# A change to a kernel

A Trainium2 kernel in raw Bass. Each change is traced through the code before it is run; then its result is given, and at the end why.

## The inputs

From the reference program:

~~~python
kernel_name = 'mk_conv_seq_d2_conv_nchw256_r2_99af2b'
~~~

The reference program's inputs, by name, type and shape:

~~~text
x: float32 [16, 128, 32, 32]
L0_conv_conv_w: float32 [128, 128]
L0_conv_bn_gamma: float32 [128]
L0_conv_bn_beta: float32 [128]
L0_conv_convW_w: float32 [128, 256, 3, 3]
L0_conv_convW_b: float32 [128]
L0_conv_bnW_gamma: float32 [128]
L0_conv_bnW_beta: float32 [128]
L1_conv_W: float32 [128, 128]
L1_conv_b: float32 [128]
~~~

## The kernel

This version passes the check below. Lines that stand in the diff are not repeated here, as marked.

~~~python
# ... lines 1 to 7 stand in the diff
    ACT = mybir.ActivationFunctionType
    IMAGES, CH, H, W = x.shape
    PIX = H * W
    HALF = PIX // 2
    BANDS = 4
    BAND = PIX // BANDS
    BANK = 512
    BH, BW = H // 2, W // 2
    TAPS = 9
    PITCH = W + 1
    SPLIT = (H + 2) * PITCH + 1
    COLS = H * PITCH + 1
    ROWS = H + 1
    EPS = 1e-5
# ... lines 22 to 27 stand in the diff
    with ctx:
        def sb(name, shape, dt=fp32):
            return ctx.enter_context(nc.sbuf_tensor(name, shape, dt))
        def sem(name):
            return ctx.enter_context(nc.semaphore(name))
        def at(ap, off, dims):
            return bass.AP(ap.tensor, ap.offset + off, [list(ap.ap[0])] + [list(d) for d in dims])
        y = sb("y", [CH, (IMAGES * ROWS + 1) * W])
        z = sb("z", [CH, IMAGES, PIX])
        x_hi = [sb(f"x_hi{k}", [CH, SPLIT], fp32r) for k in range(2)]
        x_lo = [sb(f"x_lo{k}", [CH, SPLIT], fp32r) for k in range(2)]
        r_hi = [sb(f"r_hi{k}", [CH, SPLIT], fp32r) for k in range(2)]
        r_lo = [sb(f"r_lo{k}", [CH, SPLIT], fp32r) for k in range(2)]
        w3_hi = sb("w3_hi", [CH, 2 * TAPS * CH], fp32r)
# ... lines 42 to 63 stand in the diff
        w2_in = sem("w2_in")
# ... lines 65 to 78 stand in the diff
        bands_normed = sem("bands_normed")
        r_made = sem("r_made")
        x_hi_set = sem("x_hi_set")
        r_hi_set = sem("r_hi_set")
        x_split = sem("x_split")
# ... lines 84 to 93 stand in the diff
        out_sent = sem("out_sent")
        def slot(n):
            return y[:, bass.ds(n * (ROWS * W) + W, PIX)]
        def zslot(n):
            return z[:, n, :] if isinstance(n, int) else z[:, bass.ds(n, 1), :].rearrange("p a q -> p (a q)")
        def inner(t):
            return at(t[:, :], PITCH + 1, [[PITCH, H], [1, W]])
        def rows(ap):
# ... lines 102 to 112 stand in the diff
                    sp.wait_ge(x_in[k], g * 16)
                    n = g * XQ + k
                    sp.dma_start(slot(n), x_img[:, bass.ds(n, 1), :]).then_inc(x_in[k], 16)
            with sp.Fori(0, IMAGES) as n:
                sp.wait_ge(out_ready, n + 1)
                sp.dma_start(out_img[:, bass.ds(n, 1), :], slot(n)).then_inc(out_sent, 16)
# ... lines 119 to 209 stand in the diff
                    ins = nc.scalar.activation(zb[:, b * BAND:(b + 1) * BAND], zb[:, b * BAND:(b + 1) * BAND],
                                               ACT.Relu, bias=bn1[:, 5, b:b + 1], scale=bn1[:, 4, b:b + 1])
                ins.then_inc(bands_normed, 1)
            def split_r(n, k):
# ... lines 214 to 246 stand in the diff
            def after(base, back=0):
                dve.wait_ge(dve_done, base + (count[0] - back))
# ... lines 249 to 307 stand in the diff
            after(0)
            V.tensor_scalar(bn1[:, 0, :], mv1[:, :, 1], EPS, None, ALU.add).then_inc(var1_ready, 1)
            def newton(out_r, t, v, s):
                chain(out_r, s, op=V.reciprocal)
                chain(t, out_r, out_r, ALU.mult, op=V.tensor_tensor)
                chain(t, t, v, ALU.mult, op=V.tensor_tensor)
                chain(t, t, -0.5, 1.5, ALU.mult, ALU.add, op=V.tensor_scalar)
                chain(out_r, out_r, t, ALU.mult, op=V.tensor_tensor)
            dve.wait_ge(var1_ready, 1)
            dve.wait_ge(sd1_ready, 1)
            newton(bn1[:, 2, :], bn1[:, 3, :], bn1[:, 0, :], bn1[:, 1, :])
            chain(bn1[:, 4, :], bn1[:, 2, :], g1, 0.5, ALU.mult, ALU.mult, op=V.tensor_scalar)
# ... lines 320 to 385 stand in the diff
                step(V.tensor_tensor(p1, pair(col_mid, 0), pair(col_mid, 1), ALU.min))
                after(base, 1)
                step(V.tensor_tensor(p2, pair(col_mid, 0), pair(col_mid, 1), ALU.max))
                after(base)
# ... lines 390 to 446 stand in the diff
    from concourse.bass_utils import run_bass_kernel_spmd
    nc = bacc.Bacc("TRN2", target_bir_lowering=False, num_devices=1)
    w3 = np.asarray(inputs["L0_conv_convW_w"])
    o, i = w3.shape[:2]
    half = i // 2
    w3_t = w3.reshape(o, 2, half, 9).transpose(2, 1, 3, 0).reshape(half, 18, o)
    arrays = {
        "x": inputs["x"],
        "w1_t": np.asarray(inputs["L0_conv_conv_w"]).T,
        "gamma1": inputs["L0_conv_bn_gamma"],
        "beta1": inputs["L0_conv_bn_beta"],
        "w3_t": w3_t,
# ... lines 459 to 465 stand in the diff
    arrays = {k: np.ascontiguousarray(v) for k, v in arrays.items()}
    aps = [nc.dram_tensor(k, v.shape, mybir.dt.from_np(v.dtype), kind="ExternalInput").ap() for k, v in arrays.items()]
    shape = arrays["x"].shape
    out = nc.dram_tensor("out", shape, mybir.dt.float32, kind="ExternalOutput").ap()
    wavelet_conv_median_kernel(nc, *aps, out)
    r = run_bass_kernel_spmd(nc, [arrays], core_ids=[0])
    return r.results[0]["out"]
~~~

## The check

Each version is built for the chip and then run in the instruction-level simulator with its race detector on. The run must end, and the outputs must be finite and agree with the reference within bounds. A version can fail by a data race, a semaphore race, a deadlock, NaN or inf, wrong values, a read of memory that it has not written, or a refusal by the build. The simulator fills memory that was never written with NaN and refuses most reads of bytes that still belong to an earlier tile.

## Change 1, to the kernel above

~~~diff
--- before.py
+++ after.py
@@ -1,7 +1,7 @@
 import concourse.bass as bass
 from concourse import mybir
 from contextlib import ExitStack
-def wavelet_conv_median_kernel(nc, x, w1_t, gamma1, beta1, w3_t, bias3, gamma3, beta3, gamma3_row, w2_t, bias2, out):
+def wavelet_conv_median_kernel(nc, x, w1_t, gamma1, beta1, w3_t, bias3, gamma3, beta3, w2_t, bias2, out):
     fp32 = mybir.dt.float32
     fp32r = mybir.dt.float32r
     ALU = mybir.AluOpType
@@ -22,6 +22,8 @@
     LOW = -1.0e30
     XQ = 4
     PAIRS = IMAGES // 2
+    LEAD = 4
+    ACT_SHARE = 3
     x_img = x.rearrange("n c h w -> c n (h w)")
     out_img = out.rearrange("n c h w -> c n (h w)")
     ctx = ExitStack()
@@ -42,22 +44,26 @@
         w3_lo = sb("w3_lo", [CH, 2 * TAPS * CH], fp32r)
         w1 = sb("w1", [CH, CH])
         w2 = sb("w2", [CH, CH])
-        scratch = sb("scratch", [CH, 2 * PIX + 3 * COLS])
-        tmp1 = scratch[:, 0:PIX]
-        tmp2 = scratch[:, PIX:2 * PIX]
-        col_lo, col_mid, col_hi = (scratch[:, 2 * PIX + k * COLS:2 * PIX + (k + 1) * COLS] for k in range(3))
-        w3_raw = scratch[:, 2 * PIX:2 * PIX + 2 * TAPS * CH]
-        sgn_row = scratch[:, 2 * PIX + 2 * TAPS * CH:2 * PIX + 2 * TAPS * CH + CH]
+        sorted_cols = sb("sorted_cols", [CH, 3 * COLS])
+        col_lo, col_mid, col_hi = (sorted_cols[:, k * COLS:(k + 1) * COLS] for k in range(3))
+        row_pairs = [sorted_cols[:, k * PIX:(k + 1) * PIX] for k in range(2)]
+        odd_rows = [sorted_cols[:, 2 * PIX + k * HALF:2 * PIX + (k + 1) * HALF] for k in range(2)]
+        W3_SLOTS = -(-2 * TAPS * CH // PIX)
+        w3_raw = at(z[:, IMAGES - W3_SLOTS, :], 0, [[1, 2 * TAPS * CH]])
+        syn = sb("syn", [CH, PIX])
         vec = sb("vec", [CH, 6])
         g1, b1, cb3, g3, b3, cb2 = (vec[:, k:k + 1] for k in range(6))
         stats1 = sb("stats1", [CH, BANDS, PAIRS, 6])
-        stats3 = sb("stats3", [CH, 2 * IMAGES, 6])
         mv1 = sb("mv1", [CH, BANDS, 2])
-        mv3 = sb("mv3", [CH, 2])
         bn1 = sb("bn1", [CH, 6, BANDS])
+        y_sum = sb("y_sum", [CH, IMAGES + 1])
+        y_sq = sb("y_sq", [CH, IMAGES + 1])
+        neg_shift = sb("neg_shift", [CH, 1])
+        sgn = sb("sgn", [CH, 1])
         bn3 = sb("bn3", [CH, 12])
-        conv_ps = ctx.enter_context(nc.psum_tensor("conv_ps", [CH, 2, 2, BANK], fp32))
-        one_ps = ctx.enter_context(nc.psum_tensor("one_ps", [CH, 2, 2, BANK], fp32))
+        conv_ps = ctx.enter_context(nc.psum_tensor("conv_ps", [CH, 2, PIX], fp32))
+        one_ps = ctx.enter_context(nc.psum_tensor("one_ps", [CH, 2, PIX], fp32))
+        tmp1, tmp2 = one_ps[:, 0, :], one_ps[:, 1, :]
         x_in = [sem(f"x_in{k}") for k in range(XQ)]
         vec_in = sem("vec_in")
         w1_in = sem("w1_in")
@@ -65,14 +71,17 @@
         w3_in = sem("w3_in")
         pads_set = sem("pads_set")
         w1_halved = sem("w1_halved")
-        bands_split = sem("bands_split")
         z_made = sem("z_made")
-        z_kept = sem("z_kept")
+        odd_kept = sem("odd_kept")
+        rows_split = sem("rows_split")
+        bands_made = sem("bands_made")
         dve_done = sem("dve_done")
+        pool_passed = sem("pool_passed")
         act_passed = sem("act_passed")
-        w3_signed = sem("w3_signed")
+        syn_half = sem("syn_half")
         w3_hi_set = sem("w3_hi_set")
         w3_ready = sem("w3_ready")
+        sgn_ready = sem("sgn_ready")
         var1_ready = sem("var1_ready")
         sd1_ready = sem("sd1_ready")
         bn1_ready = sem("bn1_ready")
@@ -84,10 +93,14 @@
         r_split = sem("r_split")
         conv_done = sem("conv_done")
         y_kept = sem("y_kept")
+        shift_set = sem("shift_set")
+        squares_summed = sem("squares_summed")
+        med_made = sem("med_made")
         var3_ready = sem("var3_ready")
         sd3_ready = sem("sd3_ready")
         bn3_ready = sem("bn3_ready")
         med_normed = sem("med_normed")
+        x1_made = sem("x1_made")
         med_ready = sem("med_ready")
         mix_done = sem("mix_done")
         out_ready = sem("out_ready")
@@ -102,11 +115,16 @@
             return ap.rearrange("p (h w) -> p h w", w=W)
         def fl(t):
             return t.bitcast(fp32)
+        def even_rows(ap):
+            return at(ap, 0, [[2 * W, BH], [1, W]])
+        def other_rows(ap):
+            return at(ap, W, [[2 * W, BH], [1, W]])
         block = ctx.enter_context(nc.Block())
         @block.sync
         def _(sp):
+            sp.dma_start(slot(0), x_img[:, 0, :]).then_inc(x_in[0], 16)
             sp.dma_start(w1[:, :], w1_t).then_inc(w1_in, 16)
-            for n in range(XQ):
+            for n in range(1, XQ):
                 sp.dma_start(slot(n), x_img[:, n, :]).then_inc(x_in[n], 16)
             with sp.Fori(1, IMAGES // XQ) as g:
                 for k in range(XQ):
@@ -119,91 +137,162 @@
             sp.wait_ge(out_sent, 16 * IMAGES)
         @block.gpsimd
         def _(pool):
+            G = nc.gpsimd
+            def passed(s, value):
+                pool.wait_ge(s, value)
+                pool.sem_inc(pool_passed, 1)
             for t in x_hi + x_lo + r_hi + r_lo:
                 f = fl(t[:, :])
-                nc.gpsimd.memset(f[:, 0:PITCH + 1], 0.0)
-                nc.gpsimd.memset(at(f, 2 * PITCH, [[PITCH, H - 1]]), 0.0)
-                nc.gpsimd.memset(f[:, (H + 1) * PITCH:SPLIT], 0.0)
-            nc.gpsimd.memset(at(y[:, :], 0, [[ROWS * W, IMAGES + 1], [1, W]]), LOW).then_inc(pads_set, 1)
+                G.memset(f[:, 0:PITCH + 1], 0.0)
+                G.memset(at(f, 2 * PITCH, [[PITCH, H - 1]]), 0.0)
+                G.memset(f[:, (H + 1) * PITCH:SPLIT], 0.0)
+            G.memset(at(y[:, :], 0, [[ROWS * W, IMAGES + 1], [1, W]]), LOW).then_inc(pads_set, 1)
+            def analyse_columns(n, k):
+                passed(rows_split, n + 1)
+                even = at(row_pairs[k], 0, [[HALF, 2], [2, BAND]])
+                odd = at(row_pairs[k], 1, [[HALF, 2], [2, BAND]])
+                G.tensor_tensor(at(zslot(n), 0, [[BAND, 2], [1, BAND]]), even, odd, ALU.add)
+                G.tensor_tensor(at(zslot(n), HALF, [[BAND, 2], [1, BAND]]), even, odd, ALU.subtract).then_inc(bands_made, 1)
+            for n in range(4):
+                analyse_columns(n, n % 2)
+            pool.wait_ge(w3_ready, 2)
+            with pool.Fori(2, PAIRS) as p:
+                for k in range(2):
+                    analyse_columns(p * 2 + k, k)
+            def prepare(n, k):
+                passed(bands_normed, n + 1)
+                zb = zslot(n)
+                a_h = at(zb, 0, [[BAND, 2], [1, BAND]])
+                v_d = at(zb, HALF, [[BAND, 2], [1, BAND]])
+                G.tensor_tensor(at(syn[:, :], 0, [[HALF, 2], [2, BAND]]), a_h, v_d, ALU.add)
+                G.tensor_tensor(at(syn[:, :], 1, [[HALF, 2], [2, BAND]]), a_h, v_d, ALU.subtract).then_inc(syn_half, 1)
+                passed(syn_half, n - 1)
+                low, high = rows(syn[:, 0:HALF]), rows(syn[:, HALF:PIX])
+                G.tensor_tensor(even_rows(zb), low, high, ALU.add)
+                G.tensor_tensor(other_rows(zb), low, high, ALU.subtract).then_inc(r_made, 1)
+                passed(x_hi_set, n + 1)
+                G.tensor_tensor(inner(x_lo[k]), rows(slot(n)), fl(inner(x_hi[k])), ALU.subtract).then_inc(x_split, 1)
+                passed(r_hi_set, n + 1)
+                G.tensor_tensor(inner(r_lo[k]), rows(zslot(n)), fl(inner(r_hi[k])), ALU.subtract).then_inc(r_split, 1)
+            pool.wait_ge(r_made, 2)
+            pool.wait_ge(x_split, 2)
+            pool.wait_ge(r_split, 2)
+            with pool.Fori(1, PAIRS) as p:
+                for k in range(2):
+                    prepare(p * 2 + k, k)
             for n in range(IMAGES):
                 pool.wait_ge(med_normed, n + 1)
-                nc.gpsimd.memset(at(zslot(n), 0, [[(H - 1) * W, 2], [W - 1, 2]]), 0.0).then_inc(med_ready, 1)
+                G.memset(at(zslot(n), 0, [[(H - 1) * W, 2], [W - 1, 2]]), 0.0).then_inc(med_ready, 1)
         @block.tensor
         def _(pe):
-            def bands_through_w1(n, k, reuse):
-                pe.wait_ge(bands_split, n + 1)
-                if reuse:
-                    pe.wait_ge(z_kept, n - 1)
+            def banks(ps, k, b):
+                return ps[:, k, b * BANK:(b + 1) * BANK]
+            def through_w1(n):
+                pe.wait_ge(x_in[n % XQ], 16 * (n // XQ + 1))
+                if n >= 2:
+                    pe.wait_ge(rows_split, n - 1)
                 for b in range(2):
-                    mm = nc.tensor.matmul(one_ps[:, k, b, :], w1[:, :], zslot(n)[:, b * BANK:(b + 1) * BANK], start=True, stop=True)
+                    mm = nc.tensor.matmul(banks(one_ps, n % 2, b), w1[:, :], slot(n)[:, b * BANK:(b + 1) * BANK],
+                                          start=True, stop=True)
                 mm.then_inc(z_made, 1)
+            PARTS = ((w3_lo, 0), (w3_hi, 0), (w3_hi, 1))
+            def conv_tap(k, half, parts, tap, bs):
+                dy, dx = tap // 3, tap % 3
+                col = (half * TAPS + tap) * CH
+                for i, (wt, part) in enumerate(PARTS):
+                    for b in bs:
+                        rhs = at(parts[part][:, :], (b * (H // 2) + dy) * PITCH + dx, [[PITCH, H // 2], [1, W]])
+                        mm = nc.tensor.matmul(banks(conv_ps, k, b), wt[:, col:col + CH], rhs,
+                                              start=half == 1 and tap == 0 and i == 0,
+                                              stop=half == 0 and tap == TAPS - 1 and i == 2)
+                return mm
+            def conv_x(k, bs=(0, 1)):
+                for tap in range(TAPS):
+                    conv_tap(k, 1, (x_hi[k], x_lo[k]), tap, bs)
+            def conv_r(k, bs=(0, 1)):
+                for tap in range(TAPS):
+                    mm = conv_tap(k, 0, (r_hi[k], r_lo[k]), tap, bs)
+                mm.then_inc(conv_done, 1)
+            taps = [(n, tap) for n in range(2) for tap in range(TAPS)]
             pe.wait_ge(w1_halved, 1)
-            for n in range(2):
-                bands_through_w1(n, n, False)
-            with pe.Fori(1, PAIRS) as p:
-                for k in range(2):
-                    bands_through_w1(p * 2 + k, k, True)
-            def conv_half(k, half, hi, lo, first, last):
-                for tap in range(TAPS):
-                    dy, dx = tap // 3, tap % 3
-                    col = (half * TAPS + tap) * CH
-                    for i, (wt, src) in enumerate(((w3_lo, hi), (w3_hi, hi), (w3_hi, lo))):
-                        for b in range(2):
-                            rhs = at(src[:, :], (b * (H // 2) + dy) * PITCH + dx, [[PITCH, H // 2], [1, W]])
-                            mm = nc.tensor.matmul(conv_ps[:, k, b, :], wt[:, col:col + CH], rhs,
-                                                  start=first and tap == 0 and i == 0,
-                                                  stop=last and tap == TAPS - 1 and i == 2)
-                return mm
-            def conv_x(n, k):
-                pe.wait_ge(x_split, n + 1)
-                conv_half(k, 1, x_hi[k], x_lo[k], True, False)
-            def conv_r(n, k):
-                pe.wait_ge(r_split, n + 1)
-                conv_half(k, 0, r_hi[k], r_lo[k], False, True).then_inc(conv_done, 1)
-            pe.wait_ge(w3_ready, 1)
-            pe.wait_ge(pads_set, 1)
-            for n in range(2):
-                conv_x(n, n)
-            for n in range(2):
-                conv_r(n, n)
-            with pe.Fori(1, PAIRS) as p:
+            for n in range(IMAGES):
+                through_w1(n)
+                if n == LEAD:
+                    pe.wait_ge(pads_set, 1)
+                    pe.wait_ge(w3_ready, 1)
+                    pe.wait_ge(x_split, 2)
+                if n >= LEAD:
+                    k, tap = taps.pop(0)
+                    conv_tap(k, 1, (x_hi[k], x_lo[k]), tap, (0, 1))
+            for k, tap in taps:
+                conv_tap(k, 1, (x_hi[k], x_lo[k]), tap, (0, 1))
+            pe.wait_ge(w3_ready, 2)
+            for k in range(2):
+                pe.wait_ge(r_split, k + 1)
+                conv_r(k)
+            with pe.Fori(1, PAIRS - 1) as p:
                 for k in range(2):
                     n = p * 2 + k
-                    pe.wait_ge(y_kept, n - 1)
-                    conv_x(n, k)
-                    conv_r(n, k)
-            def mix(n, k, reuse):
+                    pe.wait_ge(squares_summed, n - 1)
+                    pe.wait_ge(x_split, n + 1)
+                    conv_x(k)
+                    pe.wait_ge(r_split, n + 1)
+                    conv_r(k)
+            n = IMAGES - 2
+            pe.wait_ge(squares_summed, n - 1)
+            pe.wait_ge(x_split, n + 1)
+            conv_x(0)
+            pe.wait_ge(r_split, n + 1)
+            conv_r(0)
+            pe.wait_ge(squares_summed, n)
+            pe.wait_ge(x_split, n + 2)
+            pe.wait_ge(r_split, n + 2)
+            for b in range(2):
+                conv_x(1, (b,))
+                conv_r(1, (b,))
+            def mix(n, k):
                 pe.wait_ge(med_ready, n + 1)
-                if reuse:
-                    pe.wait_ge(out_ready, n - 1)
                 for b in range(2):
-                    mm = nc.tensor.matmul(one_ps[:, k, b, :], w2[:, :], zslot(n)[:, b * BANK:(b + 1) * BANK], start=True, stop=True)
+                    mm = nc.tensor.matmul(banks(conv_ps, k, b), w2[:, :], zslot(n)[:, b * BANK:(b + 1) * BANK], start=True, stop=True)
                 mm.then_inc(mix_done, 1)
             pe.wait_ge(w2_in, 16)
-            for n in range(2):
-                mix(n, n, False)
+            pe.wait_ge(squares_summed, IMAGES + 1)
+            for n in range(2):
+                mix(n, n)
             with pe.Fori(1, PAIRS) as p:
                 for k in range(2):
-                    mix(p * 2 + k, k, True)
+                    pe.wait_ge(out_ready, p * 2 + k - 1)
+                    mix(p * 2 + k, k)
         @block.scalar
         def _(act):
+            act.dma_start(w3_raw, w3_t.rearrange("c t o -> c (t o)")).then_inc(w3_in, 16)
             for k, v in enumerate((gamma1, beta1, bias3, gamma3, beta3, bias2)):
                 act.dma_start(vec[:, k:k + 1], v.rearrange("(c a) -> c a", a=1)).then_inc(vec_in, 16)
-            act.dma_start(sgn_row, gamma3_row.partition_broadcast(CH)).then_inc(vec_in, 16)
-            act.dma_start(w3_raw, w3_t.rearrange("c t o -> c (t o)")).then_inc(w3_in, 16)
             act.dma_start(w2[:, :], w2_t).then_inc(w2_in, 16)
             act.wait_ge(w1_in, 16)
             nc.scalar.mul(w1[:, :], w1[:, :], 0.5).then_inc(w1_halved, 1)
-            def keep_z(n, k):
-                act.wait_ge(z_made, n + 1)
-                nc.scalar.activation(zslot(n), one_ps[:, k, :, :].rearrange("p a b -> p (a b)"), ACT.Identity).then_inc(z_kept, 1)
-            with act.Fori(0, PAIRS) as p:
-                for k in range(2):
-                    keep_z(p * 2 + k, k)
-            act.wait_ge(w3_signed, 1)
-            nc.scalar.activation(w3_hi[:, :], w3_raw, ACT.Identity).then_inc(w3_hi_set, 1)
             def split_x(n, k):
                 nc.scalar.activation(inner(x_hi[k]), rows(slot(n)), ACT.Identity).then_inc(x_hi_set, 1)
+            def split_w3(half):
+                c = half * TAPS * CH
+                nc.scalar.activation(w3_hi[:, c:c + TAPS * CH], w3_raw[:, c:c + TAPS * CH], ACT.Identity).then_inc(w3_hi_set, 1)
+            def keep_odd(n, k):
+                act.wait_ge(z_made, n + 1)
+                nc.scalar.activation(rows(odd_rows[k]), other_rows(one_ps[:, k, :]), ACT.Identity).then_inc(odd_kept, 1)
+            keep_odd(0, 0)
+            keep_odd(1, 1)
+            act.wait_ge(pads_set, 1)
+            for n in range(2):
+                split_x(n, n)
+            act.wait_ge(w3_in, 16)
+            for n in range(2):
+                act.wait_ge(rows_split, n + 1)
+                keep_odd(n + 2, n)
+                split_w3(1 - n)
+            with act.Fori(2, PAIRS) as p:
+                for k in range(2):
+                    act.wait_ge(rows_split, p * 2 + k - 1)
+                    keep_odd(p * 2 + k, k)
             def norm_bands(n):
                 zb = zslot(n)
                 for b in range(BANDS):
@@ -214,33 +303,51 @@
                 act.wait_ge(r_made, n + 1)
                 act.sem_inc(act_passed, 1)
                 nc.scalar.activation(inner(r_hi[k]), rows(zslot(n)), ACT.Identity).then_inc(r_hi_set, 1)
-            act.wait_ge(pads_set, 1)
-            for n in range(2):
-                split_x(n, n)
             act.wait_ge(var1_ready, 1)
             nc.scalar.sqrt(bn1[:, 1, :], bn1[:, 0, :]).then_inc(sd1_ready, 1)
             act.wait_ge(bn1_ready, 1)
-            for n in range(2):
-                norm_bands(n)
-            for n in range(2):
-                split_r(n, n)
-            def keep_y(n, k):
-                act.wait_ge(conv_done, n + 1)
-                nc.scalar.activation(slot(n), conv_ps[:, k, :, :].rearrange("p a b -> p (a b)"), ACT.Identity).then_inc(y_kept, 1)
-            with act.Fori(0, PAIRS - 1) as p:
-                for k in range(2):
-                    n = p * 2 + k
-                    norm_bands(n + 2)
-                    keep_y(n, k)
-                    split_x(n + 2, k)
-                    split_r(n + 2, k)
-            for k in range(2):
-                keep_y(IMAGES - 2 + k, k)
+            norm_bands(0)
+            split_r(0, 0)
+            norm_bands(1)
+            split_r(1, 1)
+            def keep_y(k, count, dst, src, s):
+                act.wait_ge(conv_done, count)
+                nc.scalar.activation(dst, src, ACT.Identity, scale=sgn[:, :], accum_out=s).then_inc(y_kept, 1)
+            def square_y(src, s):
+                nc.scalar.activation(src, src, ACT.Square, bias=neg_shift[:, :], scale=sgn[:, :], accum_out=s).then_inc(squares_summed, 1)
+            def image(n, k, first=False):
+                norm_bands(n + 2)
+                keep_y(k, n + 1, slot(n), conv_ps[:, k, :], y_sum[:, bass.ds(n, 1)])
+                split_x(n + 2, k)
+                if first:
+                    act.wait_ge(y_kept, 1)
+                    nc.scalar.mul(neg_shift[:, :], y_sum[:, 0:1], -1.0 / PIX).then_inc(shift_set, 1)
+                    act.wait_ge(shift_set, 1)
+                square_y(conv_ps[:, k, :], y_sq[:, bass.ds(n, 1)])
+                split_r(n + 2, k)
+            act.wait_ge(sgn_ready, 1)
+            image(0, 0, True)
+            image(1, 1)
+            with act.Fori(1, PAIRS - 1) as p:
+                for k in range(2):
+                    image(p * 2 + k, k)
+            n = IMAGES - 2
+            keep_y(0, n + 1, slot(n), conv_ps[:, 0, :], y_sum[:, n:n + 1])
+            square_y(conv_ps[:, 0, :], y_sq[:, n:n + 1])
+            for b in range(2):
+                half = slice(b * BANK, (b + 1) * BANK)
+                keep_y(1, n + 2 + b, slot(n + 1)[:, half], conv_ps[:, 1, half], y_sum[:, n + 1 + b:n + 2 + b])
+                square_y(conv_ps[:, 1, half], y_sq[:, n + 1 + b:n + 2 + b])
             act.wait_ge(var3_ready, 1)
             nc.scalar.sqrt(bn3[:, 1:2], bn3[:, 0:1]).then_inc(sd3_ready, 1)
             act.wait_ge(bn3_ready, 1)
-            with act.Fori(0, IMAGES) as n:
-                nc.scalar.activation(zslot(n), zslot(n), ACT.Relu, bias=bn3[:, 7:8], scale=bn3[:, 5:6]).then_inc(med_normed, 1)
+            with act.Fori(0, IMAGES // 4) as g:
+                for k in range(4):
+                    n = g * 4 + k
+                    act.wait_ge(med_made, n + 1)
+                    nc.scalar.activation(zslot(n), zslot(n), ACT.Relu, bias=bn3[:, 7:8], scale=bn3[:, 5:6]).then_inc(med_normed, 1)
+                    if k < ACT_SHARE:
+                        nc.scalar.activation(slot(n), slot(n), ACT.Identity, bias=bn3[:, 10:11], scale=bn3[:, 5:6]).then_inc(x1_made, 1)
         @block.vector
         def _(dve):
             count = [0]
@@ -249,59 +356,45 @@
             def step(ins):
                 count[0] += 1
                 ins.then_inc(dve_done, 1)
-            V = nc.vector
-            def analyse(n, tmp, base, first):
-                xs = slot(n)
-                zb = zslot(n)
-                even = at(xs, 0, [[2 * W, BH], [1, W]])
-                odd = at(xs, W, [[2 * W, BH], [1, W]])
-                step(V.tensor_tensor(rows(tmp[:, 0:HALF]), even, odd, ALU.add))
-                step(V.tensor_tensor(rows(tmp[:, HALF:PIX]), even, odd, ALU.subtract))
-                after(base)
-                te = at(tmp, 0, [[HALF, 2], [2, BAND]])
-                to = at(tmp, 1, [[HALF, 2], [2, BAND]])
-                step(V.tensor_tensor(at(zb, 0, [[BAND, 2], [1, BAND]]), te, to, ALU.add))
-                count[0] += 1
-                V.tensor_tensor(at(zb, HALF, [[BAND, 2], [1, BAND]]), te, to, ALU.subtract).then_inc(bands_split, 1)
-                count[0] -= 1
-            def z_stats(p):
-                dve.wait_ge(z_kept, 2 * p + 2)
-                zz = at(z[:, 0, :], 0, [[1, 1]])
-                for b in range(BANDS):
-                    src = at(z[:, bass.ds(2 * p, 2), :].rearrange("c a q -> c (a q)"), b * BAND, [[PIX, 2], [1, BAND]])
-                    step(V.bn_stats(stats1[:, b, bass.ds(p, 1), :].rearrange("c a s -> c (a s)"), src))
-            for n in range(XQ):
-                dve.wait_ge(x_in[n], 16)
-                if n >= 1:
-                    after(0)
-                analyse(n, (tmp1, tmp2)[n % 2], 0, n == 0)
-            start = count[0]
-            with dve.Fori(1, IMAGES // XQ) as g:
-                count[0] = 0
-                for k in range(XQ):
-                    dve.wait_ge(x_in[k], g * 16 + 16)
-                    analyse(g * XQ + k, (tmp1, tmp2)[k % 2], (g - 1) * 20 + start, False)
-                for j in range(2):
-                    z_stats(g * 2 - 2 + j)
-                assert count[0] == 20
-            total = [start + 20 * (IMAGES // XQ - 1)]
-            count[0] = total[0]
             def chain(*args, op):
                 step(op(*args))
                 after(0)
-            dve.wait_ge(vec_in, 16 * 7)
-            chain(bn3[:, 2:3], g3, 0.0, None, ALU.is_lt, op=V.tensor_scalar)
-            chain(bn3[:, 2:3], bn3[:, 2:3], -2.0, 1.0, ALU.mult, ALU.add, op=V.tensor_scalar)
-            chain(sgn_row, sgn_row, 0.0, None, ALU.is_lt, op=V.tensor_scalar)
-            chain(sgn_row, sgn_row, -2.0, 1.0, ALU.mult, ALU.add, op=V.tensor_scalar)
-            dve.wait_ge(w3_in, 16)
-            V.tensor_tensor(at(w3_raw, 0, [[CH, 2 * TAPS], [1, CH]]), at(w3_raw, 0, [[CH, 2 * TAPS], [1, CH]]),
-                            at(sgn_row, 0, [[0, 2 * TAPS], [1, CH]]), ALU.mult).then_inc(w3_signed, 1)
-            dve.wait_ge(w3_hi_set, 1)
-            V.tensor_tensor(w3_lo[:, :], w3_raw, fl(w3_hi[:, :]), ALU.subtract).then_inc(w3_ready, 1)
-            dve.wait_ge(w3_ready, 1)
-            for j in range(2):
-                z_stats(PAIRS - 2 + j)
+            V = nc.vector
+            def analyse_rows(n, k):
+                dve.wait_ge(odd_kept, n + 1)
+                even = even_rows(one_ps[:, k, :])
+                V.tensor_tensor(rows(row_pairs[k][:, 0:HALF]), even, rows(odd_rows[k]), ALU.add)
+                V.tensor_tensor(rows(row_pairs[k][:, HALF:PIX]), even, rows(odd_rows[k]), ALU.subtract).then_inc(rows_split, 1)
+            def band_stats(p):
+                dve.wait_ge(bands_made, 2 * p + 2)
+                two = z[:, bass.ds(2 * p, 2), :].rearrange("c a q -> c (a q)")
+                for b in range(BANDS):
+                    ins = V.bn_stats(stats1[:, b, bass.ds(p, 1), :].rearrange("c a s -> c (a s)"),
+                                     at(two, b * BAND, [[PIX, 2], [1, BAND]]))
+                return ins
+            for n in range(2):
+                analyse_rows(n, n)
+            for n in range(2):
+                dve.wait_ge(x_hi_set, n + 1)
+                V.tensor_tensor(inner(x_lo[n]), rows(slot(n)), fl(inner(x_hi[n])), ALU.subtract).then_inc(x_split, 1)
+            for n in range(2):
+                dve.wait_ge(bands_made, n + 1)
+                analyse_rows(n + 2, n)
+                c = (1 - n) * TAPS * CH
+                dve.wait_ge(w3_hi_set, n + 1)
+                V.tensor_tensor(w3_lo[:, c:c + TAPS * CH], w3_raw[:, c:c + TAPS * CH], fl(w3_hi[:, c:c + TAPS * CH]),
+                                ALU.subtract).then_inc(w3_ready, 1)
+            band_stats(0)
+            with dve.Fori(2, PAIRS) as p:
+                for k in range(2):
+                    n = p * 2 + k
+                    dve.wait_ge(bands_made, n - 1)
+                    analyse_rows(n, k)
+                band_stats(p - 1)
+            dve.wait_ge(vec_in, 16 * 6)
+            chain(sgn[:, :], g3, 0.0, None, ALU.is_lt, op=V.tensor_scalar)
+            V.tensor_scalar(sgn[:, :], sgn[:, :], -2.0, 1.0, ALU.mult, ALU.add).then_inc(sgn_ready, 1)
+            step(band_stats(PAIRS - 1))
             after(0)
             for b in range(BANDS):
                 step(V.bn_aggr(mv1[:, b, :], stats1[:, b, :, :].rearrange("c a s -> c (a s)")))
@@ -320,66 +413,67 @@
             chain(bn1[:, 3, :], mv1[:, :, 0], bn1[:, 4, :], ALU.mult, op=V.tensor_tensor)
             chain(bn1[:, 2, 0:1], b1, 0.5, None, ALU.mult, op=V.tensor_scalar)
             V.tensor_scalar(bn1[:, 5, :], bn1[:, 3, :], -1.0, bn1[:, 2, 0:1], ALU.mult, ALU.add).then_inc(bn1_ready, 1)
-            def synthesise(n, base):
+            for t in (col_lo, col_mid, col_hi):
+                step(V.memset(at(t, 0, [[PITCH, H + 1]]), LOW))
+            def prepare(n, k):
                 zb = zslot(n)
                 a_h = at(zb, 0, [[BAND, 2], [1, BAND]])
                 v_d = at(zb, HALF, [[BAND, 2], [1, BAND]])
                 dve.wait_ge(bands_normed, n + 1)
-                step(V.tensor_tensor(at(tmp1, 0, [[HALF, 2], [2, BAND]]), a_h, v_d, ALU.add))
-                step(V.tensor_tensor(at(tmp1, 1, [[HALF, 2], [2, BAND]]), a_h, v_d, ALU.subtract))
-                after(base)
-                low, high = rows(tmp1[:, 0:HALF]), rows(tmp1[:, HALF:PIX])
-                step(V.tensor_tensor(at(zb, 0, [[2 * W, BH], [1, W]]), low, high, ALU.add))
-                V.tensor_tensor(at(zb, W, [[2 * W, BH], [1, W]]), low, high, ALU.subtract).then_inc(r_made, 1)
-            def prepare(n, k, base):
-                synthesise(n, base)
-                dve.wait_ge(x_hi_set, n + 1)
-                V.tensor_tensor(inner(x_lo[k]), rows(slot(n)), fl(inner(x_hi[k])), ALU.subtract).then_inc(x_split, 1)
+                step(V.tensor_tensor(at(syn[:, :], 0, [[HALF, 2], [2, BAND]]), a_h, v_d, ALU.add))
+                step(V.tensor_tensor(at(syn[:, :], 1, [[HALF, 2], [2, BAND]]), a_h, v_d, ALU.subtract))
+                after(0)
+                low, high = rows(syn[:, 0:HALF]), rows(syn[:, HALF:PIX])
+                step(V.tensor_tensor(even_rows(zb), low, high, ALU.add))
+                V.tensor_tensor(other_rows(zb), low, high, ALU.subtract).then_inc(r_made, 1)
                 dve.wait_ge(r_hi_set, n + 1)
-                V.tensor_tensor(inner(r_lo[k]), rows(zslot(n)), fl(inner(r_hi[k])), ALU.subtract).then_inc(r_split, 1)
-            def median(n, base):
-                top = y[:, bass.ds(n * (ROWS * W), (ROWS + 1) * W)]
-                dve.wait_ge(y_kept, n + 1)
-                for b in range(2):
-                    step(V.bn_stats(stats3[:, bass.ds(2 * n + b, 1), :].rearrange("c a s -> c (a s)"),
-                                    slot(n)[:, b * BANK:(b + 1) * BANK]))
-                even = at(top, W, [[2 * W, BH], [1, W]])
-                odd = at(top, 2 * W, [[2 * W, BH], [1, W]])
-                step(V.tensor_tensor(rows(tmp1[:, 0:HALF]), even, odd, ALU.min))
-                step(V.tensor_tensor(rows(tmp1[:, HALF:PIX]), even, odd, ALU.max))
-                third = at(top, 0, [[2 * W, BH], [3 * W, 2], [1, W]])
-                mn = at(tmp1, 0, [[W, BH], [0, 2], [1, W]])
-                mx = at(tmp1, HALF, [[W, BH], [0, 2], [1, W]])
+                V.tensor_tensor(inner(r_lo[k]), rows(zb), fl(inner(r_hi[k])), ALU.subtract).then_inc(r_split, 1)
+            for n in range(2):
+                prepare(n, n)
+            after(0)
+            def median(n, base, kept, pair0=0, pairs=BH):
+                r0, nr = 2 * pair0, 2 * pairs
+                top = y[:, bass.ds(n * (ROWS * W) + r0 * W, (nr + 2) * W)]
+                res = z[:, bass.ds(n, 1), :].rearrange("p a q -> p (a q)")
+                dve.wait_ge(y_kept, kept)
+                even = at(top, W, [[2 * W, pairs], [1, W]])
+                odd = at(top, 2 * W, [[2 * W, pairs], [1, W]])
+                third = at(top, 0, [[2 * W, pairs], [3 * W, 2], [1, W]])
+                def sorted_rows(off):
+                    return at(tmp1, off, [[W, pairs], [1, W]])
+                def twice(off):
+                    return at(tmp1, off, [[W, pairs], [0, 2], [1, W]])
                 def cols(t):
-                    return at(t, 1, [[2 * PITCH, BH], [PITCH, 2], [1, W]])
+                    return at(t, r0 * PITCH + 1, [[2 * PITCH, pairs], [PITCH, 2], [1, W]])
+                step(V.tensor_tensor(sorted_rows(0), even, odd, ALU.min))
+                step(V.tensor_tensor(sorted_rows(HALF), even, odd, ALU.max))
+                after(base, 1)
+                step(V.tensor_tensor(cols(col_mid), twice(0), third, ALU.max))
+                step(V.tensor_tensor(cols(col_lo), twice(0), third, ALU.min))
+                after(base, 2)
+                step(V.tensor_tensor(cols(col_hi), twice(HALF), third, ALU.max))
+                after(base, 2)
+                step(V.tensor_tensor(cols(col_mid), twice(HALF), cols(col_mid), ALU.min))
+                def pair(t, k):
+                    return at(t, r0 * PITCH + 1 + k, [[PITCH, nr], [2, BW]])
+                def outer(t):
+                    return at(t, r0 * PITCH, [[PITCH, nr], [2, BW], [3, 2]])
+                def both(off):
+                    return at(tmp1, off, [[BW, nr], [1, BW], [0, 2]])
+                def padded(t):
+                    return at(t, r0 * PITCH + 1, [[PITCH, nr], [2, BW], [1, 2]])
                 def body(t):
-                    return at(t, 1, [[PITCH, H], [1, W]])
-                mid = at(tmp2, 0, [[2 * W, BH], [W, 2], [1, W]])
-                after(base, 1)
-                step(V.tensor_tensor(mid, mn, third, ALU.max))
-                step(V.tensor_tensor(cols(col_lo), mn, third, ALU.min))
-                after(base, 2)
-                step(V.tensor_tensor(cols(col_hi), mx, third, ALU.max))
-                after(base, 2)
-                step(V.tensor_tensor(cols(col_mid), mid, mx, ALU.min))
-                def pair(t, k):
-                    return at(t, 1 + k, [[PITCH, H], [2, BW]])
-                def outer(t):
-                    return at(t, 0, [[PITCH, H], [2, BW], [3, 2]])
-                def both(off):
-                    return at(tmp1, off, [[BW, H], [1, BW], [0, 2]])
-                def dense(t):
-                    return at(t, 0, [[W, H], [2, BW], [1, 2]])
-                def padded(t):
-                    return at(t, 1, [[PITCH, H], [2, BW], [1, 2]])
-                p1 = at(tmp1, 0, [[BW, H], [1, BW]])
-                p2 = at(tmp1, HALF, [[BW, H], [1, BW]])
+                    return at(t, r0 * PITCH + 1, [[PITCH, nr], [1, W]])
+                p1 = at(tmp1, 0, [[BW, nr], [1, BW]])
+                p2 = at(tmp1, HALF, [[BW, nr], [1, BW]])
+                dense3 = at(tmp2, 0, [[W, nr], [2, BW], [1, 2]])
+                dense = at(tmp2, 0, [[W, nr], [1, W]])
                 after(base, 1)
                 step(V.tensor_tensor(p1, pair(col_lo, 0), pair(col_lo, 1), ALU.max))
                 after(base, 1)
                 step(V.tensor_tensor(p2, pair(col_hi, 0), pair(col_hi, 1), ALU.min))
                 after(base, 1)
-                step(V.tensor_tensor(dense(tmp2), both(0), outer(col_lo), ALU.max))
+                step(V.tensor_tensor(dense3, both(0), outer(col_lo), ALU.max))
                 after(base)
                 step(V.tensor_tensor(padded(col_lo), both(HALF), outer(col_hi), ALU.min))
                 after(base, 1)
@@ -390,57 +484,59 @@
                 step(V.tensor_tensor(padded(col_hi), both(HALF), outer(col_mid), ALU.min))
                 after(base)
                 step(V.tensor_tensor(padded(col_hi), both(0), padded(col_hi), ALU.max))
-                step(V.tensor_tensor(body(col_mid), rows(tmp2), body(col_lo), ALU.min))
+                step(V.tensor_tensor(body(col_mid), dense, body(col_lo), ALU.min))
                 after(base)
-                step(V.tensor_tensor(rows(tmp2), rows(tmp2), body(col_lo), ALU.max))
+                step(V.tensor_tensor(dense, dense, body(col_lo), ALU.max))
                 after(base)
-                step(V.tensor_tensor(rows(tmp2), rows(tmp2), body(col_hi), ALU.min))
+                step(V.tensor_tensor(dense, dense, body(col_hi), ALU.min))
                 after(base)
-                step(V.tensor_tensor(rows(zslot(n)), body(col_mid), rows(tmp2), ALU.max))
-            for n in range(2):
-                prepare(n, n, 0)
-                after(0)
-            for t in (col_lo, col_mid, col_hi):
-                step(V.memset(at(t, 0, [[PITCH, H + 1]]), LOW))
+                return V.tensor_tensor(at(res, r0 * W, [[W, nr], [1, W]]), dense, body(col_mid), ALU.max)
+            MED_STEPS = 17
             dve.wait_ge(pads_set, 1)
-            start3 = count[0]
-            count[0] = 0
-            per_pair = 2 * (3 + 20)
-            with dve.Fori(0, PAIRS - 1) as p:
-                for k in range(2):
-                    n = p * 2 + k
-                    after(p * per_pair + start3)
-                    prepare(n + 2, k, p * per_pair + start3)
-                    after(p * per_pair + start3)
-                    median(n, p * per_pair + start3)
-            assert count[0] == per_pair, count[0]
-            count[0] = start3 + per_pair * (PAIRS - 1)
-            for n in range(IMAGES - 2, IMAGES):
-                median(n, 0)
-                after(0)
-            chain(mv3[:, :], stats3[:, :, :].rearrange("c a s -> c (a s)"), op=V.bn_aggr)
-            V.tensor_scalar(bn3[:, 0:1], mv3[:, 1:2], EPS, None, ALU.add).then_inc(var3_ready, 1)
+            start = count[0]
+            with dve.Fori(0, IMAGES - 1) as n:
+                count[0] = 0
+                median(n, n * MED_STEPS + start, n + 1).then_inc(med_made, 1)
+                assert count[0] == MED_STEPS
+                dve.wait_ge(med_made, n + 1)
+            count[0] = start + MED_STEPS * (IMAGES - 1)
+            last = IMAGES - 1
+            TOP = BH // 2 - 1
+            step(median(last, 0, last + 1, 0, TOP))
+            after(0)
+            dve.wait_ge(squares_summed, IMAGES + 1)
+            step(V.reduce_sum(bn3[:, 2:3], y_sum[:, :], axis=mybir.AxisListType.X))
+            chain(bn3[:, 3:4], y_sq[:, :], mybir.AxisListType.X, op=V.reduce_sum)
+            N = IMAGES * PIX
+            chain(bn3[:, 2:3], bn3[:, 2:3], 1.0 / N, None, ALU.mult, op=V.tensor_scalar)
+            chain(bn3[:, 4:5], bn3[:, 2:3], neg_shift[:, :], ALU.add, op=V.tensor_tensor)
+            chain(bn3[:, 4:5], bn3[:, 4:5], bn3[:, 4:5], ALU.mult, op=V.tensor_tensor)
+            chain(bn3[:, 3:4], bn3[:, 3:4], 1.0 / N, EPS, ALU.mult, ALU.add, op=V.tensor_scalar)
+            V.tensor_tensor(bn3[:, 0:1], bn3[:, 3:4], bn3[:, 4:5], ALU.subtract).then_inc(var3_ready, 1)
             dve.wait_ge(var3_ready, 1)
-            sgn = bn3[:, 2:3]
-            chain(bn3[:, 8:9], g3, sgn, None, ALU.mult, op=V.tensor_scalar)
-            chain(bn3[:, 9:10], cb3, sgn, None, ALU.mult, op=V.tensor_scalar)
-            chain(bn3[:, 6:7], mv3[:, 0:1], bn3[:, 9:10], ALU.add, op=V.tensor_tensor)
+            chain(bn3[:, 8:9], g3, sgn[:, :], ALU.mult, op=V.tensor_tensor)
+            chain(bn3[:, 9:10], cb3, sgn[:, :], ALU.mult, op=V.tensor_tensor)
+            chain(bn3[:, 6:7], bn3[:, 2:3], bn3[:, 9:10], ALU.add, op=V.tensor_tensor)
+            chain(bn3[:, 6:7], bn3[:, 9:10], bn3[:, 6:7], ALU.subtract, op=V.tensor_tensor)
             dve.wait_ge(sd3_ready, 1)
             newton(bn3[:, 3:4], bn3[:, 4:5], bn3[:, 0:1], bn3[:, 1:2])
             chain(bn3[:, 5:6], bn3[:, 3:4], bn3[:, 8:9], ALU.mult, op=V.tensor_tensor)
-            chain(bn3[:, 6:7], bn3[:, 9:10], bn3[:, 6:7], ALU.subtract, op=V.tensor_tensor)
             chain(bn3[:, 6:7], bn3[:, 6:7], bn3[:, 5:6], ALU.mult, op=V.tensor_tensor)
             chain(bn3[:, 7:8], bn3[:, 6:7], b3, ALU.add, op=V.tensor_tensor)
-            step(V.tensor_tensor(bn3[:, 10:11], bn3[:, 7:8], cb2, ALU.add))
-            dve.wait_ge(dve_done, count[0])
-            V.tensor_copy(bn3[:, 11:12], bn3[:, 10:11]).then_inc(bn3_ready, 1)
-            start4 = count[0]
-            with dve.Fori(0, IMAGES) as n:
-                V.tensor_scalar(slot(n), slot(n), bn3[:, 5:6], bn3[:, 10:11], ALU.mult, ALU.add).then_inc(dve_done, 1)
-                dve.wait_ge(dve_done, n + (start4 + 1))
-                dve.wait_ge(mix_done, n + 1)
-                V.scalar_tensor_tensor(slot(n), slot(n), cb2, at(one_ps[:, 0, 0, :], (n % 2) * (2 * BANK), [[1, PIX]]),
-                                       ALU.max, ALU.add).then_inc(out_ready, 1)
+            V.tensor_tensor(bn3[:, 10:11], bn3[:, 7:8], cb2, ALU.add).then_inc(bn3_ready, 1)
+            median(last, 0, last + 2, TOP, BH - TOP).then_inc(med_made, 1)
+            dve.wait_ge(bn3_ready, 1)
+            start = count[0]
+            with dve.Fori(0, IMAGES // 4) as g:
+                for k in range(4):
+                    n = g * 4 + k
+                    if k >= ACT_SHARE:
+                        V.tensor_scalar(slot(n), slot(n), bn3[:, 5:6], bn3[:, 10:11], ALU.mult, ALU.add).then_inc(dve_done, 1)
+                        dve.wait_ge(dve_done, g * (4 - ACT_SHARE) + (start + 1 + k - ACT_SHARE))
+                    else:
+                        dve.wait_ge(x1_made, g * ACT_SHARE + (k + 1))
+                    dve.wait_ge(mix_done, n + 1)
+                    V.scalar_tensor_tensor(slot(n), slot(n), cb2, conv_ps[:, k % 2, :], ALU.max, ALU.add).then_inc(out_ready, 1)
 def kernel(**inputs):
     import numpy as np
     import concourse.bacc as bacc
@@ -459,7 +555,6 @@
         "bias3": inputs["L0_conv_convW_b"],
         "gamma3": inputs["L0_conv_bnW_gamma"],
         "beta3": inputs["L0_conv_bnW_beta"],
-        "gamma3_row": np.asarray(inputs["L0_conv_bnW_gamma"]).reshape(1, o),
         "w2_t": np.asarray(inputs["L1_conv_W"]).T,
         "bias2": inputs["L1_conv_b"],
     }
~~~

### Trace

1. Hunks in order.
- Signature and dict: `gamma3_row` goes from both.
- Constants `LEAD`, `ACT_SHARE` are added.
- Storage: `scratch` is replaced by `sorted_cols`, `syn`, and a `w3_raw` inside `z`. `tmp1`/`tmp2` move to `one_ps`. `stats3` is replaced by `y_sum`/`y_sq`/`neg_shift`/`sgn`.
- Semaphores: `odd_kept`, `rows_split`, `bands_made`, `syn_half`, `sgn_ready`, `squares_summed`, `med_made`, `x1_made` and others.
- sync: image 0 loads first.
- gpsimd: column analysis, `prepare` for images 2 on.
- tensor: w1 applied to x directly, conv taps interleaved, the last image split by bank.
- scalar: `keep_odd`, split w3, `keep_y` with sign and sum, squares, x1.
- vector: row analysis, a band-wise median with PSUM temporaries, new statistics, new tail.

2. Sizes. Two banks per image imply PIX=1024, W=32, PITCH=33, COLS=1057, with CH=128. For IMAGES, 16 is used below. `sorted_cols` has 3171 elements; `row_pairs` end at 2048 and `odd_rows` at 3072, so they fit. Scratch shrinks from 5219 to 3171+1024 elements. PSUM is 4+4 banks. `taps` holds 18 entries and IMAGES-4=12 are popped, leaving 6. An image count above 22 would pop an empty list, but y and z at 32 images would already exceed SBUF with the split buffers.

3. Does `w3_raw` in `z` get overwritten early? W3_SLOTS=3, so it takes slots 13 to 15 (2304 of 3072 elements). Pool writes slots 0 to 3, then `pool.wait_ge(w3_ready, 2)`. The second w3_ready follows both DVE subtractions, which follow both ACT copies. Closed.

4. Analysis pipeline. PE n=0,1 need x_in and w1_halved only; n=2 waits rows_split 1. ACT `keep_odd(0)` waits z_made 1; DVE waits odd_kept 1, adds and subtracts the even rows, then rows_split 1; Pool writes z, bands_made 1. For n=2, ACT waits rows_split 1 before reusing `odd_rows[0]`, and DVE waits bands_made 1 before reusing `row_pairs[0]`. Middle n=8: PE rows_split 7, ACT rows_split 7, DVE bands_made 7, all naming image 6. Last n=15: 14 each. Each VectorE operation has one PSUM input. ACT and DVE accesses to one bank are ordered by odd_kept, and PE rewrites after rows_split.

5. Can the start deadlock? PE at n=4 waits rows_split 3, w3_ready 1 and x_split 2. DVE does x_lo for 0 and 1 after ACT's `split_x`, then analyse_rows(2), for which PE has already made z_made 3. `split_w3(1)` comes first, and DVE's first c is TAPS*CH: the half that `conv_tap(k, 1, ...)` reads. analyse_rows(3) raises rows_split to 4, with nothing needed from PE n=4. No cycle.

6. Statistics. `band_stats(0)`, then p-1 = 1..6 in the loop, then 7: all eight pairs. The last one carries dve_done, and `after(0)` follows; its wait of bands_made 16 also frees `sorted_cols` for the LOW memset.

7. `prepare` on Pool. It waits r_made, x_split and r_split at 2, so DVE's increments precede Pool's. At n=2 syn_half becomes 1 and the wait is n-1=1; at n=15 both are 14. The GPSIMD page of the Trainium skill warns that consecutive Pool instructions do not synchronise the cores, but the syn reads have a semaphore wait, and the `zslot(n)` read for `r_lo[k]` and the next image's syn writes follow r_hi_set n+1, which ACT gives after its wait for r_made n+1. Overwriting `x_lo[k]` follows x_hi_set n+1, which ACT issues after conv_done n-1. `r_lo[k]` follows r_hi_set, later still on ACT.

8. ACT/PE cycle for n=0: norm_bands(2), conv_done 1, split_x(2), shift, square, split_r(2). Pool's r_made 3 needs only bands_normed 3, and r_split 3 follows r_hi_set. PE image 2 then needs squares_summed 1, x_split 3, r_split 3. Last full pair p=6 handles 12 and 13 and prepares 14 and 15. The tail gives conv_done 15, 16, 17, y_kept 17 and squares_summed 17=IMAGES+1. `y_sum` has 17 columns and the last index is 16. Bank b of the last image is written while ACT does not use it. Square writes fp32 to PSUM, which the PSUM page permits.

9. Median count: min, max, mid, lo, hi, mid = 6; p1, p2, dense3, padded lo = 10; p1, p2 = 12; padded hi twice = 14; body mid, dense, dense = 17. It matches MED_STEPS. Waits: `after(base, 2)` at count 5 demands 3, which covers col_mid before its in-place min; p1 after ≥5 covers readers 3 and 4 of tmp1; p2 after ≥6 covers reader 6. The last result is covered by med_made n+1. Does any operation have two PSUM inputs? Each pairs tmp1 or tmp2 with y or a column buffer, so none does. `dense` serves as output and single PSUM input.

10. Split last median. TOP=7 covers rows 0 to 13, reading y up to row 14, inside half 0 (rows 0 to 15), with y_kept 16. The second starts at row 14 after y_kept 17. ACT meanwhile writes rows 16 up, so the bytes are disjoint. Column pads at multiples of 33 up to 1056 were set by the memset, so `outer` reads nothing unwritten.

11. Arithmetic. Scaling the output by `sgn` per output channel replaces scaling weights per output column. Variance is E[(y-s)²]-(mean-s)², with `neg_shift` = -s and EPS included. Slot 6 becomes -mean after the two operations, and newton touches 3 and 4 only. w1 before the wavelet commutes with it, since both are linear on different axes.

12. Tail. bn3_ready precedes the second median, which still increments med_made to 16, so ACT at n=15 proceeds. x1_made target g*3+k+1; dve_done target g+start+1 for k=3; mix reuse waits out_ready n-1. conv_ps is free after squares_summed 17. Slot n is rewritten by ACT only after med_made n+1, so the median read is over.

13. No fault was found. The riskiest access is `tmp1, tmp2` in `one_ps`, once shared with PE and ACT; `dve.wait_ge(bands_made, 2 * p + 2)` at the last pair closes it, since all earlier use precedes bands_made 16. Remaining doubt is in builder rules for Pool writing fp32r and in unprinted lines. A pass is forecast.

Verdict before the run: it passes the check (chance of passing: 80 in 100).

### Result

The version passed the check.

## Why change 1 passed

A near version failed with a semaphore race:

~~~text
SemaphoreRace: Pool (I-294) increments semaphore 129:r_split from 2 to 3 and is not ordered after PE (I-604)'s wait for it >= 2, which can be met by DVE (I-1647) (incremented it to 2) and also by this update: on hardware the wait may pass after either.
~~~

From that version to this one:

~~~diff
--- before.py
+++ after.py
@@ -176,4 +176,6 @@
                 G.tensor_tensor(inner(r_lo[k]), rows(zslot(n)), fl(inner(r_hi[k])), ALU.subtract).then_inc(r_split, 1)
             pool.wait_ge(r_made, 2)
+            pool.wait_ge(x_split, 2)
+            pool.wait_ge(r_split, 2)
             with pool.Fori(1, PAIRS) as p:
                 for k in range(2):
@@ -489,5 +491,5 @@
                 step(V.tensor_tensor(dense, dense, body(col_hi), ALU.min))
                 after(base)
-                V.tensor_tensor(at(res, r0 * W, [[W, nr], [1, W]]), dense, body(col_mid), ALU.max).then_inc(med_made, 1)
+                return V.tensor_tensor(at(res, r0 * W, [[W, nr], [1, W]]), dense, body(col_mid), ALU.max)
             MED_STEPS = 17
             dve.wait_ge(pads_set, 1)
@@ -495,5 +497,5 @@
             with dve.Fori(0, IMAGES - 1) as n:
                 count[0] = 0
-                median(n, n * MED_STEPS + start, n + 1)
+                median(n, n * MED_STEPS + start, n + 1).then_inc(med_made, 1)
                 assert count[0] == MED_STEPS
                 dve.wait_ge(med_made, n + 1)
@@ -501,5 +503,5 @@
             last = IMAGES - 1
             TOP = BH // 2 - 1
-            median(last, 0, last + 1, 0, TOP)
+            step(median(last, 0, last + 1, 0, TOP))
             after(0)
             dve.wait_ge(squares_summed, IMAGES + 1)
@@ -523,5 +525,5 @@
             chain(bn3[:, 7:8], bn3[:, 6:7], b3, ALU.add, op=V.tensor_tensor)
             V.tensor_tensor(bn3[:, 10:11], bn3[:, 7:8], cb2, ALU.add).then_inc(bn3_ready, 1)
-            median(last, 0, last + 2, TOP, BH - TOP)
+            median(last, 0, last + 2, TOP, BH - TOP).then_inc(med_made, 1)
             dve.wait_ge(bn3_ready, 1)
             start = count[0]
~~~

The place easiest to break is the hand-over of `r_split` from DVE, which counts images 0 and 1, to Pool, which counts from image 2. PE waits `r_split` at `k + 1`, so its second wait (>= 2) must mean that DVE has written `r_lo[1]`.

In the near version Pool's first increment was held back by `passed(r_hi_set, 3)`. ACT gives that value after `conv_done` 1, and PE's `conv_r(0)` gives `conv_done` 1 before PE's wait for 2. The chain therefore ordered Pool neither after that wait nor after DVE's second increment. The message names this: Pool takes `r_split` from 2 to 3, and PE's wait for >= 2 can be met by DVE's or by Pool's update. Had Pool come first, PE could have read `r_lo[1]` unfinished.

In hunk 1, `pool.wait_ge(r_split, 2)` stands before the Pool loop, so both DVE increments have landed before Pool adds a third. The rule comes from the message: a wait must not be one that can be met by one increment and also, in its place, by another that is unordered with it. By the code, `x_split` was already ordered: PE waits for 2 before the convolution whose `conv_done` releases Pool's third increment.

The trace in hindsight. The forecast was right. Step 7 decided it: the `r_made`, `x_split` and `r_split` waits at 2 make "DVE's increments precede Pool's", though it did not trace PE's wait for `r_split` 2.

Step 11 is false in "newton touches 3 and 4 only": the call writes `bn3` columns 3 and 4 but also reads 0 and 1. The conclusion about column 6 stands.

Step 8 is false in "needs only bands_normed 3": Pool's `r_made` 3 also stands behind the three waits at 2 of step 7 and Pool's own `syn_half` wait. No cycle follows, since DVE reaches those counts with nothing from norm_bands(2), image 2's `prepare` or its convolution.

Step 9's "Each pairs tmp1 or tmp2 with y or a column buffer" is too wide: the first min and max and the four `p1` and `p2` operations read no PSUM. Its conclusion that no operation has two PSUM inputs stands.

Recounted and right: 17 median steps, `y_kept` 17, `squares_summed` 17, `med_made` 16, `bands_made` 16 with 16 images.

Step 2 assumed the 16 images, CH=128, and for W=32 a square image, which two banks do not imply. Step 13's doubt about Pool writing fp32r is settled for the build and simulator; a chip run is not run.

To carry over. When a change moves later increments of one semaphore to a second engine, check that this engine first waits for the first engine's last count, or is otherwise ordered, for every earlier wait that its increment could meet, after that wait or after the increments that the wait counted.
